# A change to a kernel

A Trainium2 kernel in raw Bass. Each change is traced through the code before it is run; then its result is given, and at the end why.

## The inputs

From the reference program:

~~~python
kernel_name = 'mk_audio_tower_d1_tok_audfeat2048_r4_e97e9c'
~~~

The reference program's inputs, by name, type and shape:

~~~text
x: float32 [128, 375, 512]
L0_attn_Wq: float32 [512, 512]
L0_attn_Wk: float32 [128, 512]
L0_attn_Wv: float32 [128, 512]
L0_attn_Wo: float32 [512, 512]
L0_ffn_gate_w: float32 [512, 8]
L0_ffn_w1: float32 [8, 512, 448]
L0_ffn_w2: float32 [8, 448, 512]
L0_ffn_w3: float32 [8, 512, 448]
L0_ffn_sw1: float32 [512, 448]
L0_ffn_sw2: float32 [448, 512]
L0_ffn_sw3: float32 [512, 448]
L0_ffn_expert_bias: float32 [8]
~~~

## The kernel

This version passes the check below. Parts that the changes do not touch are left out, as marked.

~~~python
from contextlib import ExitStack
import concourse.bass as bass
from concourse import mybir
F32 = mybir.dt.float32
F32R = mybir.dt.float32r
BF16 = mybir.dt.bfloat16
I32 = mybir.dt.int32
U32 = mybir.dt.uint32
ALU = mybir.AluOpType
ACT = mybir.ActivationFunctionType
AX = mybir.AxisListType
P = 128
# ... lines 13 to 17 left out
    def __init__(self, sem, per=1, batches=None):
        self.sem, self.per, self.batches = sem, per, batches
    def at(self, batch, k=None):
        j, off = batch
        if self.batches and isinstance(j, int) and 2 * j + off >= self.batches:
            j, off, k = 0, self.batches - 1, None
        value = 2 * self.per * j + (self.per * off + (self.per if k is None else k))
        return max(value, 0) if isinstance(value, int) else value
class DmaSignal:
    def __init__(self, even, odd, per=1):
        self.sems, self.per = (even, odd), per
    def of(self, batch):
        return self.sems[batch[1] % 2]
    def at(self, batch):
        value = 16 * self.per * batch[0] + 16 * self.per * (batch[1] // 2 + 1)
        return max(value, 0) if isinstance(value, int) else value
def back(batch, k):
    return (batch[0], batch[1] - k)
def audio_tower(nc, x, wq, wk, wv, wo, gate_w, w1, w2, w3, sw1, sw2, sw3, expert_bias, cos, sin, out):
    NB, C3, D = x.shape
    C = C3 // 3
    E, _, HID = w1.shape
    HD = 64
    NH = wq.shape[0] // HD
    NKV = wk.shape[0] // HD
    G = NH // NKV
    QKV = (NH + 2 * NKV) * HD
    QK = (NH + NKV) * HD
    KC = D // P
    HC = 4
    HW = HID // HC
    HG = HID + E
# ... lines 50 to 57 left out
    VW = HD + 1
# ... lines 59 to 62 left out
    with ExitStack() as ctx:
# ... lines 64 to 71 left out
        ps = ctx.enter_context(nc.psum_tensor("ps", [P, 8, 512], F32))
# ... lines 73 to 77 left out
        wqkv = resident("wqkv", [P, KC, QKV])
        woT = resident("woT", [P, KC, D])
        w1g = resident("w1g", [P, KC, HG])
        w3s = resident("w3s", [P, KC, HID])
        w2s = resident("w2s", [P, HC, D])
        TAIL = HID - 3 * P
# ... lines 84 to 95 left out
        vaug = sbuf("vaug", [P, NKV, VW], F32, tower)
        vT = [sbuf(f"vT_{part}", [P, KC, C], F32R, tower) for part in ("high", "low")]
        with ExitStack() as c0:
            s_raw, s_const, s_const2, s_pe, s_hi, s_lo, s_set, s_empty = (
                c0.enter_context(nc.semaphore(n)) for n in
# ... lines 101 to 116 left out
            with nc.Block() as block:
# ... lines 118 to 157 left out
                def _(dve):
# ... lines 159 to 162 left out
                    nc.vector.memset(vaug[:, :, HD:VW], 1.0).then_inc(s_set, 1)
                    dve.wait_ge(s_const2, 2)
                    nc.vector.tensor_copy(tri[:], trif[:]).then_inc(s_set, 1)
                    for n, (_, w, col) in enumerate(jobs):
                        dve.wait_ge(s_hi, n + 1)
                        nc.vector.tensor_tensor(w[1][:, :, col:col + P],
                                                ps[:, n % 2, :].rearrange("p (k m) -> p k m", k=KC),
                                                w[0][:, :, col:col + P].bitcast(F32), ALU.subtract).then_inc(s_lo, 1)
                    for n, (raw, w) in enumerate(direct):
                        dve.wait_ge(s_hi, len(jobs) + n + 1)
                        if n < 2:
                            nc.vector.tensor_tensor(w[1][:], raw[:], w[0][:].bitcast(F32), ALU.subtract).then_inc(s_lo, 1)
# ... lines 175 to 177 left out
                    nc.vector.tensor_tensor(w2s[1][0:TAIL, 3, :], raw_2[0:TAIL, 3, :],
                                            w2s[0][0:TAIL, 3, :].bitcast(F32), ALU.subtract).then_inc(s_lo, 1)
                @block.tensor
                def _(pe):
                    pe.wait_ge(s_raw, 16 * N_LOADS)
                    pe.wait_ge(s_const2, 2)
                    for n, (src, _, _) in enumerate(jobs):
                        if n >= 2:
                            pe.wait_ge(s_lo, n - 1)
                        for k in range(KC):
                            last = nc.tensor.transpose(ps[:, n % 2, k * P:(k + 1) * P], src[:, k * P:(k + 1) * P],
                                                       ident[:])
                        last.then_inc(s_pe, 1)
                @block.scalar
                def _(act):
                    for n, (_, w, col) in enumerate(jobs):
                        act.wait_ge(s_pe, n + 1)
                        nc.scalar.activation(w[0][:, :, col:col + P],
                                             ps[:, n % 2, :].rearrange("p (k m) -> p k m", k=KC),
                                             ACT.Copy).then_inc(s_hi, 1)
                    act.wait_ge(s_raw, 16 * N_LOADS)
                    for raw, w in direct:
                        nc.scalar.activation(w[0][:], raw[:], ACT.Copy).then_inc(s_hi, 1)
# ... lines 201 to 214 left out
        st2, ag2 = one("st2", [P, 6]), one("ag2", [P, 2])
        ve1, rs1 = one("ve1", [P, 1]), one("rs1", [P, 1])
        ve2, rs2 = one("ve2", [P, 1]), one("rs2", [P, 1])
        xn = one("xn", [P, D])
        xT = parts("xT", [P, KC, P])
        rc = one("rc", [P, QK])
        rsn = one("rsn", [P, QK])
        qkT = parts("qkT", [P, NH // 2 + 1, C])
        prob = one("prob", [P, NKV, G * C])
        rden = one("rden", [P, NH])
        attn = one("attn", [P, NH, HD])
        aT = parts("aT", [P, KC, P])
        h2 = pair("h2", [P, D])
        y = pair("y", [P, D])
        yT = parts("yT", [P, KC, P])
# ... lines 230 to 232 left out
        hT = parts("hT", [P, HC, P])
        h3 = pair("h3", [P, D])
# ... lines 235 to 244 left out
        x_in, h3_out, y_out = (dma_signal(n) for n in ("x_in", "h3_out", "y_out"))
        scattered = dma_signal("scattered", 2)
        wo_ps, xT_ps, vT_ps, eT_ps = signal("wo_ps"), signal("xT_ps"), signal("vT_ps"), signal("eT_ps", KC)
        q_ps, yT_ps, kv_ps = signal("q_ps"), signal("yT_ps"), signal("kv_ps")
        up_ps, qk_ps, rT_ps, hT_ps = signal("up_ps", 2), signal("qk_ps", KC), signal("rT_ps"), signal("hT_ps")
        s_ps, o_ps, pv_ps, aT_ps = signal("s_ps", 2), signal("o_ps"), signal("pv_ps", 2), signal("aT_ps")
        rank_ps, dn_ps = signal("rank_ps"), signal("dn_ps")
        xT_hi, vT_hi, yT_hi, v_sb, th_sb = (signal(n) for n in ("xT_hi", "vT_hi", "yT_hi", "v_sb", "th_sb"))
        ex_sb, e_sb, qkT_hi, hT_hi = signal("ex_sb"), signal("e_sb", KC), signal("qkT_hi"), signal("hT_hi")
        tanh_sb, p_sb = signal("tanh_sb", 2), signal("p_sb", 2)
        aT_hi, qk_hi, e_hi, vT_sb = signal("aT_hi"), signal("qk_hi"), signal("e_hi", KC), signal("vT_sb")
        e_norm = signal("e_norm", KC)
        h_sb, st1_sb, ag1_sb, xn_sb = signal("h_sb"), signal("st1_sb"), signal("ag1_sb"), signal("xn_sb")
        h2_sb, st2_sb, ag2_sb, y_sb = signal("h2_sb"), signal("st2_sb"), signal("ag2_sb"), signal("y_sb")
        xT_lo, max_sb, yT_lo = signal("xT_lo"), signal("max_sb", KC), signal("yT_lo")
        rope_sb, nl_sb, ga_sb, gb_sb = signal("rope_sb", 3), signal("nl_sb"), signal("ga_sb"), signal("gb_sb")
        qkT_lo, hT_lo, pick, m16_sb = signal("qkT_lo"), signal("hT_lo"), signal("pick", 12), signal("m16_sb")
        rden_sb, attn_sb, rz_sb = signal("rden_sb", 2), signal("attn_sb", 2), signal("rz_sb")
        e_lo = signal("e_lo", KC)
        h3_sb, aT_lo, place = signal("h3_sb"), signal("aT_lo"), signal("place", 5)
        qk_lo, rope_add, vT_lo, x_scaled = signal("qk_lo"), signal("rope_add"), signal("vT_lo"), signal("x_scaled")
        ve1_sb, rs1_sb, ve2_sb, rs2_sb = signal("ve1_sb"), signal("rs1_sb"), signal("ve2_sb"), signal("rs2_sb")
        past = sem("past")
        def alone(eng):
            eng.sem_inc(past, 1)
        def product(pe, dst, lhs, rhs, rows, c0, c1, lo, at):
            for i, (a, b) in enumerate(PASSES):
                if i == 2:
                    pe.wait_ge(lo, at)
                for k in range(KC):
                    last = nc.tensor.matmul(dst, lhs[a][:rows, k, 0:C], rhs[b][:rows, k, c0:c1],
                                            start=(k == 0 and i == 0), stop=(k == KC - 1 and i == 2))
            return last
# ... lines 278 to 285 left out
            for n in range(NB - 2, NB + LAG):
                static(n)
        QS = 1.0 / float(C) ** 0.25
        RANKS = D - 2 * E
# ... lines 290 to 295 stand in the diff
                def rows_of(table, batch):
                    row0 = C * (2 * batch[0] + batch[1])
                    return table[row0:row0 + C, :] if isinstance(row0, int) else table[bass.ds(row0, C), :]
                def load(b):
                    sp.wait_ge(qk_lo.sem, qk_lo.at(back(b, 2)))
                    sp.wait_ge(vT_ps.sem, vT_ps.at(back(b, 2)))
                    alone(sp)
                    n = 2 * b[0] + b[1]
                    src = x[n] if isinstance(n, int) else x[bass.ds(n, 1)].rearrange("o c d -> (o c) d")
                    sp.dma_start(X[b[1] % 2][0:C, :, :],
                                 src.rearrange("(a c) d -> c a d", a=3)).then_inc(x_in.of(b), 16)
                def step(t, has, n):
# ... lines 308 to 312 left out
                    if has(2):
                        sp.wait_ge(y_sb.sem, y_sb.at(f))
                        alone(sp)
                        sp.dma_start(rows_of(normed, f), y[f[1] % 2][0:C, :]).then_inc(y_out.of(f), 16)
                    if has(3):
                        sp.wait_ge(h3_sb.sem, h3_sb.at(g))
                        alone(sp)
                        sp.dma_start(rows_of(out, g), h3[g[1] % 2][0:C, :]).then_inc(h3_out.of(g), 16)
                each_step(sp, step)
                for b in ((0, NB - 2), (0, NB - 1)):
                    sp.wait_ge(h3_out.of(b), h3_out.at(b))
                    sp.wait_ge(y_out.of(b), y_out.at(b))
            @block.tensor
            def _(pe):
                def turn(bank, src):
                    for k in range(KC):
                        last = nc.tensor.transpose(ps[:, bank, k * C:(k + 1) * C], src[0:C, k * P:(k + 1) * P],
                                                   ident[0:C, 0:C])
                    return last
                def step(t, has, n):
                    a, f, g = back(t, 1), back(t, 2), back(t, 3)
                    p, pf = t[1] % 2, f[1] % 2
                    def down_part(k, part, c=0, last=False):
                        return nc.tensor.matmul(ps[0:C, 6, :], hT[c][:, k, 0:C], w2s[part][:, k, 0:D],
                                                start=(k == 0 and part == 0 and c == 0), stop=last)
                    def scores(i):
                        if i == 0:
                            pe.wait_ge(qk_hi.sem, qk_hi.at(t))
                            pe.wait_ge(qk_lo.sem, qk_lo.at(t))
                            pe.wait_ge(e_lo.sem, e_lo.at(a))
# ... lines 343 to 347 left out
                        for n_, (b, c) in enumerate(PASSES):
                            last = nc.tensor.matmul(ps[:, (i + 1) % 2, :], qk[b][0:C, 0, i * P:(i + 1) * P],
                                                    qk[c][0:C, 1, :], start=(n_ == 0), stop=(n_ == 2))
                        last.then_inc(qk_ps.sem, 1)
                    def turn_weights(j):
                        if j == 0:
                            pe.wait_ge(e_norm.sem, e_norm.at(t))
                        elif j == 2:
                            pe.wait_ge(attn_sb.sem, attn_sb.at(f))
                        elif j == 3:
                            pe.wait_ge(e_lo.sem, e_lo.at(t, 2))
                        for i in range(KC):
                            last = nc.tensor.transpose(ps[:, E_BANK[j], i * P:(i + 1) * P], e[:, i, j * P:(j + 1) * P],
                                                       ident[:])
                        last.then_inc(eT_ps.sem, 1)
                    def blend(j, c, b):
                        return nc.tensor.matmul(ps[0:C, 0, :], vT[b][:, j, :], e_cut[c][:, j, :],
                                                start=(j == 0 and b == 0 and c == 0), stop=(j == KC - 1 and c == 1))
                    def attend(kv):
                        pe.wait_ge(p_sb.sem, p_sb.at(f, kv + 1))
                        for j in range(G):
                            last = nc.tensor.matmul(ps[0:C, 7 - kv, j * VW:(j + 1) * VW],
                                                    prob[0:C, kv, j * C:(j + 1) * C], vaug[0:C, kv, :],
                                                    start=True, stop=True)
                        last.then_inc(pv_ps.sem, 1)
                    if has(0):
# ... lines 374 to 380 stand in the diff
                        scores(3)
                    if has(0):
                        pe.wait_ge(x_in.of(t), x_in.at(t))
                        pe.wait_ge(qkT_lo.sem, qkT_lo.at(f))
                        for k in range(KC):
                            last = nc.tensor.transpose(ps[:, 2, k * C:(k + 1) * C],
                                                       X[p][0:C, 2, k * P:(k + 1) * P], ident[0:C, 0:C])
                        last.then_inc(vT_ps.sem, 1)
                    if has(1):
                        pe.wait_ge(xn_sb.sem, xn_sb.at(a))
                        pe.wait_ge(place.sem, place.at(back(g, 1)))
                        turn(3, xn).then_inc(xT_ps.sem, 1)
                    if has(2):
                        pe.wait_ge(v_sb.sem, v_sb.at(f))
                        pe.wait_ge(gb_sb.sem, gb_sb.at(g))
                        attend(0)
# ... lines 397 to 405 stand in the diff
                        for k in range(3):
                            nc.tensor.transpose(ps[:, 2, k * C:(k + 1) * C], gb[0:C, k * P:(k + 1) * P],
                                                ident[0:C, 0:C])
                        nc.tensor.transpose(ps[0:TAIL, 2, 3 * C:4 * C], gb[0:C, 3 * P:HID],
                                            ident[0:C, 0:C]).then_inc(hT_ps.sem, 1)
                    if has(2):
                        pe.wait_ge(attn_sb.sem, attn_sb.at(f))
                        pe.wait_ge(xT_lo.sem, xT_lo.at(a))
                        turn(3, attn[:, :, :].rearrange("p a b -> p (a b)")).then_inc(aT_ps.sem, 1)
                    if has(0):
# ... lines 416 to 428 stand in the diff
                            for k in range(3):
                                down_part(k, part)
                        pe.wait_ge(hT_lo.sem, hT_lo.at(g))
                        for part in range(2):
                            down_part(3, part)
                        for k in range(3):
                            last = down_part(k, 0, c=1, last=(k == 2))
                        last.then_inc(dn_ps.sem, 1)
                        pe.wait_ge(m16_sb.sem, m16_sb.at(g))
                        pe.wait_ge(aT_lo.sem, aT_lo.at(f))
                        nc.tensor.matmul(ps[0:C, 3, RANKS:RANKS + E], tri[0:C, 0:C], m16[0:C, :],
                                         start=True, stop=True)
# ... lines 441 to 447 stand in the diff
                        pe.wait_ge(hT_lo.sem, hT_lo.at(g))
                        if has(0):
                            pe.wait_ge(vT_sb.sem, vT_sb.at(t))
                        for k in range(NH // 2 + 1):
                            last = nc.tensor.transpose(ps[:, 2 + k // 4, (k % 4) * C:(k % 4 + 1) * C],
# ... lines 453 to 489 stand in the diff
                def hi_part(dst, bank):
                    return nc.scalar.activation(dst[0][:, :, 0:C], ps[:, bank, 0:KC * C].rearrange("p (k c) -> p k c", k=KC),
                                                ACT.Copy)
                def round_scores(b):
                    act.wait_ge(x_in.of(b), x_in.at(b))
                    act.wait_ge(qk_ps.sem, qk_ps.at(back(b, 2)))
                    nc.scalar.activation(X[b[1] % 2][0:C, 0:2, :], X[b[1] % 2][0:C, 0:2, :], ACT.Copy,
                                         scale=QS).then_inc(x_scaled.sem, 1)
                    act.wait_ge(x_scaled.sem, x_scaled.at(b))
                    nc.scalar.activation(qk_high[b[1] % 2][0:C, :, :], X[b[1] % 2][0:C, 0:2, :],
                                         ACT.Copy).then_inc(qk_hi.sem, 1)
                def step(t, has, n):
# ... lines 502 to 509 left out
                        nc.scalar.activation(e[:, i, :], ps[:, (i + 1) % 2, :], ACT.Exp,
                                             bias=negmax[:, i:i + 1],
                                             accum_out=total[:, i:i + 1]).then_inc(e_sb.sem, 1)
                    def weights_hi(j):
                        act.wait_ge(eT_ps.sem, eT_ps.at(t, j + 1))
# ... lines 515 to 525 stand in the diff
                        act.wait_ge(up_ps.sem, up_ps.at(g, 1))
                        act.wait_ge(ga_sb.sem, ga_sb.at(back(g, 1)))
                        nc.scalar.activation(th[0:C, :], ps[0:C, 6, 0:HID], ACT.Tanh, scale=0.5).then_inc(th_sb.sem, 1)
                        act.wait_ge(nl_sb.sem, nl_sb.at(g))
                        act.wait_ge(pick.sem, pick.at(back(g, 1)))
                        nc.scalar.activation(ex[0:C, :], ps[0:C, 6, HID:HG], ACT.Exp, bias=nl[0:C, :],
                                             accum_out=se[0:C, :]).then_inc(ex_sb.sem, 1)
# ... lines 533 to 538 stand in the diff
                        act.wait_ge(kv_ps.sem, kv_ps.at(f))
                        hi_part(xT, 3).then_inc(xT_hi.sem, 1)
                    if has(0):
                        weights(3)
                        act.wait_ge(vT_ps.sem, vT_ps.at(t))
                        act.wait_ge(vT_lo.sem, vT_lo.at(a))
                        nc.scalar.activation(vT_full[:, :, :], ps[:, 2, 0:KC * C].rearrange("p (k c) -> p k c", k=KC),
                                             ACT.Copy).then_inc(vT_sb.sem, 1)
                        act.wait_ge(rz_sb.sem, rz_sb.at(t))
# ... lines 548 to 557 stand in the diff
                        nc.scalar.activation(hT[0][:, 0:3, 0:C], ps[:, 2, 0:3 * C].rearrange("p (k c) -> p k c", k=3),
# ... lines 559 to 573 stand in the diff
                    if has(-1):
# ... lines 575 to 598 stand in the diff
                def lo_part(dst, bank):
                    return nc.vector.tensor_tensor(dst[1][:, :, 0:C], ps[:, bank, 0:KC * C].rearrange(
                        "p (k c) -> p k c", k=KC), dst[0][:, :, 0:C].bitcast(F32), ALU.subtract)
                def step(t, has, n):
                    a, f, g = back(t, 1), back(t, 2), back(t, 3)
                    pa, pf, pg = a[1] % 2, f[1] % 2, g[1] % 2
# ... lines 605 to 610 left out
                    def weights_lo(j):
                        dve.wait_ge(e_hi.sem, e_hi.at(t, j + 1))
                        dve.wait_ge(o_ps.sem, o_ps.at(a))
                        nc.vector.tensor_tensor(e_cut[1][:, j, :], ps[:, E_BANK[j], :], e_cut[0][:, j, :].bitcast(F32),
                                                ALU.subtract).then_inc(e_lo.sem, 1)
                    def normalise(kv):
                        dve.wait_ge(pv_ps.sem, pv_ps.at(f, kv + 1))
                        av = ps[0:C, 7 - kv, 0:G * VW].rearrange("p (j d) -> p j d", j=G)
                        rd_v = rden[0:C, kv * G:(kv + 1) * G]
                        nc.vector.reciprocal(rd_v, av[:, :, HD]).then_inc(rden_sb.sem, 1)
                        dve.wait_ge(rden_sb.sem, rden_sb.at(f, kv + 1))
                        dve.wait_ge(aT_ps.sem, aT_ps.at(g))
                        nc.vector.tensor_tensor(attn[0:C, kv * G:(kv + 1) * G, :], av[:, :, 0:HD],
                                                rd_v[:, :, None].to_broadcast([C, G, HD]),
                                                ALU.mult).then_inc(attn_sb.sem, 1)
# ... lines 626 to 632 left out
                    if has(1):
# ... lines 634 to 636 left out
                        alone(dve)
                        nc.vector.bn_aggr(ag1[0:C, :], st1[0:C, :]).then_inc(ag1_sb.sem, 1)
                    if has(3):
                        dve.wait_ge(th_sb.sem, th_sb.at(g))
                        dve.wait_ge(pick.sem, pick.at(back(g, 1)))
                        nc.vector.tensor_reduce(nl[0:C, :], ps[0:C, 6, HID:HG], AX.X, ALU.max,
# ... lines 643 to 645 left out
                    if has(1):
                        dve.wait_ge(rs1_sb.sem, rs1_sb.at(a))
                        dve.wait_ge(xT_ps.sem, xT_ps.at(f))
                        nc.vector.tensor_scalar(xn[0:C, :], h[pa][0:C, :], ag1[0:C, 0:1], rs1[0:C, :],
                                                ALU.subtract, ALU.mult).then_inc(xn_sb.sem, 1)
                    if has(3):
                        dve.wait_ge(ex_sb.sem, ex_sb.at(g))
                        nc.vector.scalar_tensor_tensor(ga[0:C, :], th[0:C, :], 1.0, ps[0:C, 6, 0:HID],
                                                       ALU.add, ALU.mult).then_inc(ga_sb.sem, 1)
                        dve.wait_ge(ga_sb.sem, ga_sb.at(g))
                        dve.wait_ge(up_ps.sem, up_ps.at(g))
                        dve.wait_ge(hT_ps.sem, hT_ps.at(back(g, 1)))
                        nc.vector.scalar_tensor_tensor(gb[0:C, :], ga[0:C, :], 0.5, ps[0:C, 7, 0:HID],
                                                       ALU.mult, ALU.mult).then_inc(gb_sb.sem, 1)
                    if has(0):
                        maxima(1)
                    if has(3):
                        dve.wait_ge(place.sem, place.at(back(g, 1)))
                        chosen(nc.vector.reciprocal(rse[0:C, :], se[0:C, :]))
                        chosen(nc.vector.tensor_scalar(sc[0:C, :], ex[0:C, :], rse[0:C, :], None, ALU.mult))
                        chosen(nc.vector.tensor_tensor(met[0:C, :], sc[0:C, :], bias_t[0:C, :], ALU.add))
                        alone(dve)
                        chosen(nc.vector.max(v8[0:C, :], met[0:C, :]))
                    if has(1):
                        dve.wait_ge(xT_hi.sem, xT_hi.at(a))
                        lo_part(xT, 3).then_inc(xT_lo.sem, 1)
# ... lines 672 to 678 left out
                    if has(3):
                        alone(dve)
                        chosen(nc.vector.max_index(i8[0:C, :], v8[0:C, :], met[0:C, :]))
                        chosen(nc.vector.tensor_copy(i2[0:C, :], i8[0:C, 0:2]))
                        for k in range(2):
                            chosen(nc.vector.tensor_scalar(oh[0:C, k, :], iota8[0:C, :], i2[0:C, k:k + 1], None,
                                                           ALU.is_equal))
# ... lines 686 to 709 stand in the diff
                        nc.vector.tensor_tensor(rc[0:C, :].rearrange("p (h d) -> p h d", h=heads),
                                                flat.rearrange("p (h d) -> p h d", h=heads),
                                                cos_t[0:C, None, :].to_broadcast([C, heads, HD]),
                                                ALU.mult).then_inc(rope_sb.sem, 1)
                        turned = rsn[0:C, :].rearrange("p (h s d) -> p h s d", h=heads, s=2)
                        for s in range(2):
                            sines = sin_t[0:C, None, s * (HD // 2):(s + 1) * (HD // 2)]
                            nc.vector.tensor_tensor(turned[:, :, s, :], halves[:, :, 1 - s, :],
# ... lines 718 to 723 stand in the diff
                        dve.wait_ge(h2_sb.sem, h2_sb.at(f))
                        nc.vector.bn_stats(st2[0:C, :], h2[pf][0:C, :]).then_inc(st2_sb.sem, 1)
                        dve.wait_ge(st2_sb.sem, st2_sb.at(f))
# ... lines 727 to 750 stand in the diff
                            chosen(nc.vector.scalar_tensor_tensor(junk[0:C, :], sc[0:C, :], 1.0, oh[0:C, k, :],
                                                                  ALU.mult, ALU.mult, accum_out=entry[k][pg][0:C, 1:2]))
                        chosen(nc.vector.tensor_scalar(tokf[:], tokf[:], float(C), None, ALU.add))
                        for k in range(2):
# ... lines 755 to 762 stand in the diff
                        placed(nc.vector.tensor_tensor(base[:, :], ps[:, 3, RANKS + E:RANKS + 2 * E], base[:, :], ALU.add), 2)
                        for k in range(2):
                            placed(nc.vector.scalar_tensor_tensor(junk[0:C, :], posb[0:C, :], 1.0, oh[0:C, k, :],
                                                                  ALU.mult, ALU.mult, accum_out=slotf[0:C, k:k + 1]), 3 + k)
                        placed(nc.vector.tensor_copy(slot[pg][0:C, :], slotf[0:C, :]), 5)
                each_step(dve, step)
            @block.gpsimd
            def _(pool):
                last_entry = pool.to_reg(REGIONS - 1)
                def rstd(b, aggr, ve, rs, aggr_sb, ve_done, rs_done, rs_used):
                    pool.wait_ge(aggr_sb.sem, aggr_sb.at(b))
                    pool.wait_ge(rs_used.sem, rs_used.at(back(b, 1)))
                    alone(pool)
                    nc.gpsimd.tensor_scalar(ve[0:C, :], aggr[0:C, 1:2], EPS, None, ALU.add).then_inc(ve_done.sem, 1)
                    pool.wait_ge(ve_done.sem, ve_done.at(b))
                    alone(pool)
                    nc.gpsimd.tensor_tensor(out=rs[0:C, :], in0=ve[0:C, :], in1=mhalf[0:C, :],
                                            op=ALU.pow).then_inc(rs_done.sem, 1)
                def cut_scores(b):
# ... lines 782 to 784 left out
                    alone(pool)
                    nc.gpsimd.tensor_tensor(out=qk_low[0:C, :, :], in0=X[q][0:C, 0:2, :],
                                            in1=qk_high[q][0:C, :, :].bitcast(F32),
                                            op=ALU.subtract).then_inc(qk_lo.sem, 1)
                def step(t, has, n):
                    a, f, g = back(t, 1), back(t, 2), back(t, 3)
                    if n == 0:
# ... lines 792 to 797 stand in the diff
                        alone(pool)
# ... lines 799 to 810 stand in the diff
                        if has(2):
                            pool.wait_ge(y_sb.sem, y_sb.at(f))
                            alone(pool)
                        cut_scores(back(t, -1))
                    if has(3):
                        pool.wait_ge(pick.sem, pick.at(g))
                        pool.wait_ge(place.sem, place.at(g))
                        alone(pool)
                        for k in range(2):
                            nc.gpsimd.indirect_dma_start(
                                routed, bass.IndirectOffsetOnAxis(ap=slot[g[1] % 2][0:C, k:k + 1], axis=0),
                                entry[k][g[1] % 2][0:C, :], None, bounds_check=last_entry,
                                oob_is_err=False).then_inc(scattered.of(g), 16)
                each_step(pool, step)
                for b in ((0, NB - 2), (0, NB - 1)):
                    pool.wait_ge(scattered.of(b), scattered.at(b))
# ... lines 827 to 831 left out
        with ExitStack() as c1:
# ... lines 833 to 841 left out
            with nc.Block() as block:
# ... lines 843 to 849 left out
                def _(dve):
# ... lines 851 to 856 left out
                    then(nc.vector.tensor_tensor(groups[:], base[0:1, :], skip[:], ALU.subtract))
                    then(nc.vector.tensor_scalar(groups[:], groups[:], float(P - 1), None, ALU.add))
# ... lines 859 to 862 left out
                    then(nc.vector.tensor_scalar(groups[:], groups[:], float(GROUP_TILES - 1),
                                                 float((1 << THIRD) // GROUP_TILES + 1), ALU.add, ALU.mult))
# ... lines 865 to 882 left out
        with ExitStack() as c2:
# ... lines 884 to 886 left out
            FULL = 3
            TAIL = HID - FULL * P
# ... lines 889 to 912 left out
            rT_ps, u_ps, d_ps = tiles("t_rT_ps"), tiles("t_u_ps", 2), tiles("t_d_ps")
# ... lines 914 to 936 left out
            with nc.Block() as block:
                @block.sync
                def _(sp):
                    def at(table, group):
                        n = 2 * group[0] + group[1]
                        return table[0:1, n:n + 1] if isinstance(n, int) else table[0:1, bass.ds(n, 1)]
                    def fetch_entries(group):
# ... lines 944 to 951 left out
                        sp.dma_start(entries[group[1] % 2][:], routed[bass.ds(row, GROUP), :].rearrange(
                            "(p i) c -> p i c", p=P)).then_inc(entries_in.of(group), 16)
                    def fetch_weights(group):
# ... lines 955 to 957 left out
                        sp.dma_start(raws[0][:], w1[bass.ds(ex, 1)].rearrange(
                            "o (k p) h -> p (o k) h", p=P)).then_inc(w_in[0].of(group), 16)
# ... lines 960 to 962 left out
                        sp.dma_start(raws[1][:, :, 0:TAIL], third[:, :, FULL * P:HID]).then_inc(w_in[1].of(group), 16)
                        sp.dma_start(raws[1][:, :, TAIL:HID], third[:, :, 0:FULL * P]).then_inc(w_in[1].of(group), 16)
# ... lines 965 to 967 left out
                        sp.dma_start(raws[2][:, 0:FULL, :], second[:, 0:FULL * P, :].rearrange(
                            "o (k p) h -> p (o k) h", p=P)).then_inc(w_in[2].of(group), 16)
# ... lines 970 to 984 left out
                def _(pe):
                    def turn_rows(group, i):
# ... lines 987 to 989 left out
                        for k in range(KC):
                            last = nc.tensor.transpose(ps[:, i % 2, k * P:(k + 1) * P],
                                                       rows[i][:, k * P:(k + 1) * P], ident[:])
                        last.then_inc(rT_ps.sem, 1)
# ... lines 994 to 1049 left out
                def _(act):
                    def split_up(group, n):
                        act.wait_ge(w_in[n].of(group), w_in[n].at(group))
                        act.wait_ge(u_ps.sem, u_ps.at(block_of(back(group, 2), FULL)))
                        nc.scalar.activation(W13[group[1] % 2][0][:, :, n * HID:(n + 1) * HID], raws[n][:],
                                             ACT.Copy).then_inc(w_hi[n].sem, 1)
                    def split_down(group):
                        act.wait_ge(w_in[2].of(group), w_in[2].at(group))
                        act.wait_ge(d_ps.sem, d_ps.at(tile_of(back(group, 2), T - 1)))
                        nc.scalar.activation(W2[group[1] % 2][0][:], raws[2][:], ACT.Copy).then_inc(w_hi[2].sem, 1)
# ... lines 1060 to 1063 left out
                    def rows_hi(group, i):
                        act.wait_ge(rT_ps.sem, rT_ps.at(tile_of(group, i)))
                        nc.scalar.activation(rT[0][:, :, i * P:(i + 1) * P], ps[:, i % 2, :].rearrange(
                            "p (k c) -> p k c", k=KC), ACT.Copy).then_inc(rT_hi.sem, 1)
# ... lines 1068 to 1073 left out
                    def inner_hi(group, c, n=P):
                        act.wait_ge(gb_sb.sem, gb_sb.at(block_of(group, c)))
                        nc.scalar.activation(uT[0][0:n, c, :], gb[c % 2][0:n, :], ACT.Copy).then_inc(uT_hi.sem, 1)
                    def work(group, first, left):
# ... lines 1078 to 1102 left out
                        nc.scalar.activation(vb[0:TAIL, :], ps[TAIL:P, 4, 0:GROUP], ACT.Copy).then_inc(vb_sb.sem, 1)
# ... lines 1104 to 1271 left out
~~~

## The check

Each version is built for the chip and then run in the instruction-level simulator with its race detector on. The run must end, and the outputs must be finite and agree with the reference within bounds. A version can fail by a data race, a semaphore race, a deadlock, NaN or inf, wrong values, a read of memory that it has not written, or a refusal by the build. The simulator fills memory that was never written with NaN and refuses most reads of bytes that still belong to an earlier tile. The race detector takes semaphore waits and drains, with what follows from them, as order. Queue order serves between TensorE's matmuls and transposes, except in the row-tile case below; on another engine it does not order a compute instruction's write after an earlier compute instruction's read, whatever the distance. It also counts as data races, when nothing orders them, two engines on one PSUM bank and 32-partition quadrant, reads included; two matmuls from different row tiles of one tiling mode into one bank and quadrant; and two Pool instructions in which different Q7 cores both read or both write the same 16 partitions, the cores being counted from each operand's start partition. A wait on an engine's compute instruction covers its earlier compute instructions. Most reads of SBUF or PSUM bytes last written under another tensor's name are refused, padding included.

## Change 1, to the kernel above

~~~diff
--- before.py
+++ after.py
@@ -290,6 +290,7 @@
         CAPF = 50.0
         TANH = 1.0 / (16.0 * CAPF)
         E_BANK = (0, 1, 6, 1)
+        S_BANK = (5, 4)
         with nc.Block() as block:
             @block.sync
             def _(sp):
@@ -374,7 +375,7 @@
                         scores(0)
                         scores(1)
                     if has(3):
-                        pe.wait_ge(tanh_sb.sem, tanh_sb.at(f))
+                        pe.wait_ge(h2_sb.sem, h2_sb.at(g))
                         product(pe, ps[0:C, 7, 0:HID], yT, w3s, P, 0, HID, yT_lo.sem, yT_lo.at(g)).then_inc(up_ps.sem, 1)
                     if has(0):
                         scores(2)
@@ -397,9 +398,12 @@
                         pe.wait_ge(ga_sb.sem, ga_sb.at(g))
                         attend(1)
                     if has(1):
-                        pe.wait_ge(yT_lo.sem, yT_lo.at(g))
+                        pe.wait_ge(tanh_sb.sem, tanh_sb.at(f))
                         pe.wait_ge(xT_hi.sem, xT_hi.at(a))
                         product(pe, ps[0:C, 4, :], xT, wqkv, P, 0, D, xT_lo.sem, xT_lo.at(a)).then_inc(q_ps.sem, 1)
+                    if has(1):
+                        pe.wait_ge(tanh_sb.sem, tanh_sb.at(f))
+                        product(pe, ps[0:C, 5, 0:QKV - D], xT, wqkv, P, D, QKV, xT_lo.sem, xT_lo.at(a)).then_inc(kv_ps.sem, 1)
                     if has(3):
                         pe.wait_ge(gb_sb.sem, gb_sb.at(g))
                         pe.wait_ge(vT_sb.sem, vT_sb.at(t))
@@ -416,13 +420,11 @@
                         turn_weights(0)
                         turn_weights(1)
                         turn_weights(2)
-                    if has(1):
-                        pe.wait_ge(tanh_sb.sem, tanh_sb.at(f))
-                        product(pe, ps[0:C, 5, 0:QKV - D], xT, wqkv, P, D, QKV, xT_lo.sem, xT_lo.at(a)).then_inc(kv_ps.sem, 1)
                     if has(2):
                         pe.wait_ge(aT_hi.sem, aT_hi.at(f))
                         product(pe, ps[0:C, 7, :], aT, woT, P, 0, D, aT_lo.sem, aT_lo.at(f)).then_inc(wo_ps.sem, 1)
                     if has(3):
+                        pe.wait_ge(attn_sb.sem, attn_sb.at(f))
                         pe.wait_ge(e_lo.sem, e_lo.at(t, 3))
                         pe.wait_ge(hT_hi.sem, hT_hi.at(g))
                         for part in range(2):
@@ -441,7 +443,17 @@
                         nc.tensor.matmul(ps[:, 3, RANKS + E:RANKS + 2 * E], ones16[0:C, :], m16[0:C, :],
                                          start=True, stop=True).then_inc(rank_ps.sem, 1)
                     if has(0):
+                        pe.wait_ge(vT_lo.sem, vT_lo.at(t))
+                        pe.wait_ge(e_lo.sem, e_lo.at(t, 1))
+                        for j in range(3):
+                            pe.wait_ge(e_hi.sem, e_hi.at(t, j + 1))
+                            for b in range(2):
+                                blend(j, 0, b)
                         turn_weights(3)
+                    if has(2):
+                        pe.wait_ge(y_sb.sem, y_sb.at(f))
+                        pe.wait_ge(rope_sb.sem, rope_sb.at(a))
+                        turn(4, y[pf]).then_inc(yT_ps.sem, 1)
                     if has(1):
                         pe.wait_ge(rope_add.sem, rope_add.at(a))
                         pe.wait_ge(aT_lo.sem, aT_lo.at(f))
@@ -453,37 +465,32 @@
                                                        rc[0:C, k * P:(k + 1) * P], ident[0:C, 0:C])
                         last.then_inc(rT_ps.sem, 1)
                     if has(0):
-                        pe.wait_ge(vT_lo.sem, vT_lo.at(t))
-                        pe.wait_ge(e_lo.sem, e_lo.at(t, 1))
-                        for j in range(KC):
-                            pe.wait_ge(e_hi.sem, e_hi.at(t, j + 1))
-                            for b in range(2):
-                                blend(j, 0, b)
-                    if has(2):
-                        pe.wait_ge(y_sb.sem, y_sb.at(f))
-                        pe.wait_ge(rope_sb.sem, rope_sb.at(a))
-                        turn(4, y[pf]).then_inc(yT_ps.sem, 1)
+                        pe.wait_ge(e_lo.sem, e_lo.at(t, 3))
+                        for j in range(3):
+                            blend(j, 1, 0)
+                        pe.wait_ge(e_hi.sem, e_hi.at(t, KC))
+                        for b in range(2):
+                            blend(3, 0, b)
+                        for j in range(3, KC):
+                            pe.wait_ge(e_lo.sem, e_lo.at(t, j + 1))
+                            last = blend(j, 1, 0)
+                        last.then_inc(o_ps.sem, 1)
+                    if has(2):
+                        pe.wait_ge(yT_hi.sem, yT_hi.at(f))
+                        pe.wait_ge(h3_sb.sem, h3_sb.at(g))
+                        product(pe, ps[0:C, 6, 0:HG], yT, w1g, P, 0, HG, yT_lo.sem, yT_lo.at(f)).then_inc(up_ps.sem, 1)
                     if has(1):
                         pe.wait_ge(qkT_lo.sem, qkT_lo.at(a))
                         pe.wait_ge(v_sb.sem, v_sb.at(a))
                         pe.wait_ge(rope_sb.sem, rope_sb.at(a))
-                        pe.wait_ge(h2_sb.sem, h2_sb.at(f))
+                        pe.wait_ge(yT_lo.sem, yT_lo.at(f))
                         for kv in range(NKV):
                             r = slice(kv * HD, (kv + 1) * HD)
                             for i, (b, c) in enumerate(PASSES):
-                                last = nc.tensor.matmul(ps[0:C, 5 + 2 * kv, 0:G * C], qkT[b][r, NH // 2, :],
+                                last = nc.tensor.matmul(ps[0:C, S_BANK[kv], 0:G * C], qkT[b][r, NH // 2, :],
                                                         qkT[c][r, 0:G, :].rearrange("p a b -> p (a b)"),
                                                         start=(i == 0), stop=(i == 2))
                             last.then_inc(s_ps.sem, 1)
-                    if has(0):
-                        for j in range(KC):
-                            pe.wait_ge(e_lo.sem, e_lo.at(t, j + 1))
-                            last = blend(j, 1, 0)
-                        last.then_inc(o_ps.sem, 1)
-                    if has(2):
-                        pe.wait_ge(yT_hi.sem, yT_hi.at(f))
-                        pe.wait_ge(h3_sb.sem, h3_sb.at(g))
-                        product(pe, ps[0:C, 6, 0:HG], yT, w1g, P, 0, HG, yT_lo.sem, yT_lo.at(f)).then_inc(up_ps.sem, 1)
                 each_step(pe, step)
             @block.scalar
             def _(act):
@@ -515,11 +522,11 @@
                         act.wait_ge(o_ps.sem, o_ps.at(a))
                         nc.scalar.activation(e_cut[0][:, j, :], ps[:, E_BANK[j], :], ACT.Copy).then_inc(e_hi.sem, 1)
                     def soften(kv):
-                        act.wait_ge(s_ps.sem, s_ps.at(a, kv + 1))
-                        act.wait_ge(pv_ps.sem, pv_ps.at(f))
-                        nc.scalar.activation(prob[0:C, kv, :], ps[0:C, 5 + 2 * kv, 0:G * C], ACT.Tanh,
+                        act.wait_ge(s_ps.sem, s_ps.at(f, kv + 1))
+                        act.wait_ge(pv_ps.sem, pv_ps.at(g))
+                        nc.scalar.activation(prob[0:C, kv, :], ps[0:C, S_BANK[kv], 0:G * C], ACT.Tanh,
                                              scale=TANH).then_inc(tanh_sb.sem, 1)
-                        act.wait_ge(tanh_sb.sem, tanh_sb.at(a, kv + 1))
+                        act.wait_ge(tanh_sb.sem, tanh_sb.at(f, kv + 1))
                         nc.scalar.activation(prob[0:C, kv, :], prob[0:C, kv, :], ACT.Exp,
                                              scale=CAPF).then_inc(p_sb.sem, 1)
                     if has(3):
@@ -533,6 +540,10 @@
                     if has(0):
                         weights(0)
                         weights(1)
+                    if has(2):
+                        soften(0)
+                        soften(1)
+                    if has(0):
                         weights(2)
                     if has(1):
                         act.wait_ge(xT_ps.sem, xT_ps.at(a))
@@ -548,10 +559,19 @@
                         for i in range(KC):
                             nc.scalar.activation(e[:, i, :], e[:, i, :], ACT.Copy,
                                                  scale=rz[:, i:i + 1]).then_inc(e_norm.sem, 1)
+                    if has(1):
+                        act.wait_ge(kv_ps.sem, kv_ps.at(a))
+                        act.wait_ge(pv_ps.sem, pv_ps.at(f))
+                        nc.scalar.activation(vaug[0:C, :, 0:HD], ps[0:C, 5, QK - D:QKV - D].rearrange(
+                            "p (g d) -> p g d", g=NKV), ACT.Copy).then_inc(v_sb.sem, 1)
                     if has(2):
                         act.wait_ge(aT_ps.sem, aT_ps.at(f))
                         act.wait_ge(wo_ps.sem, wo_ps.at(g))
                         hi_part(aT, 3).then_inc(aT_hi.sem, 1)
+                    if has(0):
+                        weights_hi(0)
+                        weights_hi(1)
+                        weights_hi(2)
                     if has(3):
                         act.wait_ge(hT_ps.sem, hT_ps.at(g))
                         act.wait_ge(dn_ps.sem, dn_ps.at(back(g, 1)))
@@ -559,15 +579,7 @@
                                              ACT.Copy)
                         nc.scalar.activation(hT[0][0:TAIL, 3, 0:C], ps[0:TAIL, 2, 3 * C:4 * C],
                                              ACT.Copy).then_inc(hT_hi.sem, 1)
-                    if has(1):
-                        act.wait_ge(kv_ps.sem, kv_ps.at(a))
-                        act.wait_ge(pv_ps.sem, pv_ps.at(f))
-                        nc.scalar.activation(vaug[0:C, :, 0:HD], ps[0:C, 5, QK - D:QKV - D].rearrange(
-                            "p (g d) -> p g d", g=NKV), ACT.Copy).then_inc(v_sb.sem, 1)
-                    if has(0):
-                        weights_hi(0)
-                        weights_hi(1)
-                        weights_hi(2)
+                    if has(0):
                         act.wait_ge(vT_sb.sem, vT_sb.at(t))
                         act.wait_ge(o_ps.sem, o_ps.at(a))
                         nc.scalar.activation(vT[0][:, :, :], vT_full[:, :, :], ACT.Copy).then_inc(vT_hi.sem, 1)
@@ -575,24 +587,20 @@
                         round_scores(back(t, -1))
                     if has(0):
                         weights_hi(3)
+                    if has(2):
+                        act.wait_ge(yT_ps.sem, yT_ps.at(f))
+                        act.wait_ge(up_ps.sem, up_ps.at(g))
+                        hi_part(yT, 4).then_inc(yT_hi.sem, 1)
                     if has(1):
                         act.wait_ge(rT_ps.sem, rT_ps.at(a))
                         act.wait_ge(s_ps.sem, s_ps.at(f))
                         nc.scalar.activation(qkT[0][:, 0:4, :], ps[:, 2, 0:4 * C].rearrange("p (k c) -> p k c", k=4),
                                              ACT.Copy)
                         nc.scalar.activation(qkT[0][:, 4, :], ps[:, 3, 0:C], ACT.Copy).then_inc(qkT_hi.sem, 1)
-                    if has(2):
-                        act.wait_ge(yT_ps.sem, yT_ps.at(f))
-                        act.wait_ge(up_ps.sem, up_ps.at(g))
-                        hi_part(yT, 4).then_inc(yT_hi.sem, 1)
-                    if has(1):
-                        soften(0)
                     if has(0):
                         act.wait_ge(o_ps.sem, o_ps.at(t))
                         act.wait_ge(h2_sb.sem, h2_sb.at(f))
                         nc.scalar.activation(h[p][0:C, :], ps[0:C, 0, :], ACT.Copy).then_inc(h_sb.sem, 1)
-                    if has(1):
-                        soften(1)
                 each_step(act, step)
             @block.vector
             def _(dve):
@@ -686,24 +694,9 @@
                         dve.wait_ge(rank_ps.sem, rank_ps.at(back(g, 1)))
                         nc.vector.tensor_tensor(m16[0:C, :], oh[0:C, 0, :], oh[0:C, 1, :],
                                                 ALU.add).then_inc(m16_sb.sem, 1)
-                    if has(2):
-                        dve.wait_ge(aT_hi.sem, aT_hi.at(f))
-                        lo_part(aT, 3).then_inc(aT_lo.sem, 1)
-                    if has(3):
-                        dve.wait_ge(hT_hi.sem, hT_hi.at(g))
-                        nc.vector.tensor_tensor(hT[1][:, 0:3, 0:C],
-                                                ps[:, 2, 0:3 * C].rearrange("p (k c) -> p k c", k=3),
-                                                hT[0][:, 0:3, 0:C].bitcast(F32), ALU.subtract)
-                        nc.vector.tensor_tensor(hT[0][TAIL:P, 3, 0:C], ps[0:TAIL, 2, 3 * C:4 * C],
-                                                hT[0][0:TAIL, 3, 0:C].bitcast(F32),
-                                                ALU.subtract).then_inc(hT_lo.sem, 1)
-                    if has(0):
-                        weights_lo(0)
-                        weights_lo(1)
-                        weights_lo(2)
                     if has(1):
                         dve.wait_ge(rT_ps.sem, rT_ps.at(f))
-                        dve.wait_ge(v_sb.sem, v_sb.at(a))
+                        dve.wait_ge(kv_ps.sem, kv_ps.at(a))
                         heads = QK // HD
                         flat = ps[0:C, 4:6, :].rearrange("p a b -> p (a b)")[:, 0:QK]
                         halves = flat.rearrange("p (h s d) -> p h s d", h=heads, s=2)
@@ -718,6 +711,21 @@
                                                     sines.to_broadcast([C, heads, HD // 2]),
                                                     ALU.mult).then_inc(rope_sb.sem, 1)
                     if has(2):
+                        dve.wait_ge(aT_hi.sem, aT_hi.at(f))
+                        lo_part(aT, 3).then_inc(aT_lo.sem, 1)
+                    if has(0):
+                        weights_lo(0)
+                        weights_lo(1)
+                        weights_lo(2)
+                    if has(3):
+                        dve.wait_ge(hT_hi.sem, hT_hi.at(g))
+                        nc.vector.tensor_tensor(hT[1][:, 0:3, 0:C],
+                                                ps[:, 2, 0:3 * C].rearrange("p (k c) -> p k c", k=3),
+                                                hT[0][:, 0:3, 0:C].bitcast(F32), ALU.subtract)
+                        nc.vector.tensor_tensor(hT[0][TAIL:P, 3, 0:C], ps[0:TAIL, 2, 3 * C:4 * C],
+                                                hT[0][0:TAIL, 3, 0:C].bitcast(F32),
+                                                ALU.subtract).then_inc(hT_lo.sem, 1)
+                    if has(2):
                         dve.wait_ge(wo_ps.sem, wo_ps.at(f))
                         nc.vector.tensor_tensor(h2[pf][0:C, :], ps[0:C, 7, :], h[pf][0:C, :],
                                                 ALU.add).then_inc(h2_sb.sem, 1)
@@ -727,24 +735,6 @@
                         dve.wait_ge(y_sb.sem, y_sb.at(g))
                         alone(dve)
                         nc.vector.bn_aggr(ag2[0:C, :], st2[0:C, :]).then_inc(ag2_sb.sem, 1)
-                    if has(0):
-                        weights_lo(3)
-                    if has(2):
-                        dve.wait_ge(rs2_sb.sem, rs2_sb.at(f))
-                        dve.wait_ge(y_out.of(back(f, 2)), y_out.at(back(f, 2)))
-                        nc.vector.tensor_scalar(y[pf][0:C, :], h2[pf][0:C, :], ag2[0:C, 0:1], rs2[0:C, :],
-                                                ALU.subtract, ALU.mult).then_inc(y_sb.sem, 1)
-                    if has(1):
-                        dve.wait_ge(qkT_hi.sem, qkT_hi.at(a))
-                        nc.vector.tensor_tensor(qkT[1][:, 0:4, :], ps[:, 2, 0:4 * C].rearrange("p (k c) -> p k c", k=4),
-                                                qkT[0][:, 0:4, :].bitcast(F32), ALU.subtract)
-                        nc.vector.tensor_tensor(qkT[1][:, 4, :], ps[:, 3, 0:C], qkT[0][:, 4, :].bitcast(F32),
-                                                ALU.subtract).then_inc(qkT_lo.sem, 1)
-                    if has(3):
-                        dve.wait_ge(dn_ps.sem, dn_ps.at(g))
-                        dve.wait_ge(h3_out.of(back(g, 2)), h3_out.at(back(g, 2)))
-                        nc.vector.tensor_tensor(h3[pg][0:C, :], ps[0:C, 6, :], h2[pg][0:C, :],
-                                                ALU.add).then_inc(h3_sb.sem, 1)
                     if has(3):
                         dve.wait_ge(scattered.of(back(g, 2)), scattered.at(back(g, 2)))
                         for k in range(2):
@@ -755,8 +745,26 @@
                             last = nc.vector.tensor_copy(entry[k][pg][0:C, 0:1].bitcast(I32), tokf[0:C, :])
                         chosen(last)
                     if has(2):
+                        dve.wait_ge(rs2_sb.sem, rs2_sb.at(f))
+                        dve.wait_ge(y_out.of(back(f, 2)), y_out.at(back(f, 2)))
+                        nc.vector.tensor_scalar(y[pf][0:C, :], h2[pf][0:C, :], ag2[0:C, 0:1], rs2[0:C, :],
+                                                ALU.subtract, ALU.mult).then_inc(y_sb.sem, 1)
+                    if has(3):
+                        dve.wait_ge(dn_ps.sem, dn_ps.at(g))
+                        dve.wait_ge(h3_out.of(back(g, 2)), h3_out.at(back(g, 2)))
+                        nc.vector.tensor_tensor(h3[pg][0:C, :], ps[0:C, 6, :], h2[pg][0:C, :],
+                                                ALU.add).then_inc(h3_sb.sem, 1)
+                    if has(0):
+                        weights_lo(3)
+                    if has(2):
                         dve.wait_ge(yT_hi.sem, yT_hi.at(f))
                         lo_part(yT, 4).then_inc(yT_lo.sem, 1)
+                    if has(1):
+                        dve.wait_ge(qkT_hi.sem, qkT_hi.at(a))
+                        nc.vector.tensor_tensor(qkT[1][:, 0:4, :], ps[:, 2, 0:4 * C].rearrange("p (k c) -> p k c", k=4),
+                                                qkT[0][:, 0:4, :].bitcast(F32), ALU.subtract)
+                        nc.vector.tensor_tensor(qkT[1][:, 4, :], ps[:, 3, 0:C], qkT[0][:, 4, :].bitcast(F32),
+                                                ALU.subtract).then_inc(qkT_lo.sem, 1)
                     if has(3):
                         dve.wait_ge(rank_ps.sem, rank_ps.at(g))
                         placed(nc.vector.tensor_tensor(posb[0:C, :], ps[0:C, 3, RANKS:RANKS + E], base[0:C, :], ALU.add), 1)
@@ -792,6 +800,12 @@
                         cut_scores(t)
                     if has(1):
                         rstd(a, ag1, ve1, rs1, ag1_sb, ve1_sb, rs1_sb, xn_sb)
+                    if has(1):
+                        pool.wait_ge(rope_sb.sem, rope_sb.at(a))
+                        pool.wait_ge(rT_ps.sem, rT_ps.at(f))
+                        alone(pool)
+                        nc.gpsimd.tensor_tensor(out=rc[0:C, :], in0=rc[0:C, :], in1=rsn[0:C, :],
+                                                op=ALU.add).then_inc(rope_add.sem, 1)
                     if has(0):
                         pool.wait_ge(vT_hi.sem, vT_hi.at(t))
                         pool.wait_ge(o_ps.sem, o_ps.at(a))
@@ -799,12 +813,6 @@
                         nc.gpsimd.tensor_tensor(out=vT[1][:, :, 0:C], in0=vT_full[:, :, :],
                                                 in1=vT[0][:, :, 0:C].bitcast(F32),
                                                 op=ALU.subtract).then_inc(vT_lo.sem, 1)
-                    if has(1):
-                        pool.wait_ge(rope_sb.sem, rope_sb.at(a))
-                        pool.wait_ge(rT_ps.sem, rT_ps.at(f))
-                        alone(pool)
-                        nc.gpsimd.tensor_tensor(out=rc[0:C, :], in0=rc[0:C, :], in1=rsn[0:C, :],
-                                                op=ALU.add).then_inc(rope_add.sem, 1)
                     if has(2):
                         rstd(f, ag2, ve2, rs2, ag2_sb, ve2_sb, rs2_sb, y_sb)
                     if has(-1):
~~~

### Trace

1. Hunks in order.
 - `S_BANK = (5, 4)`: the tower's score banks, formerly 5 and 7.
 - PE, `up_ps` second half: bank 7 now gated by `h2_sb.at(g)`.
 - PE, q and kv products: adjacent, banks 4 and 5, both gated by `tanh_sb.at(f)`; the old kv block is removed.
 - PE, down product: adds `attn_sb.at(f)`, bank 6.
 - PE, blends: split into j<3 high, later j<3 low, then j=3; bank 0.
 - PE, `turn(4, y[pf])`: moved before the rope transposes. The w1g product moves before the S matmuls, which now wait `yT_lo.at(f)`.
 - ACT, `soften`: moved one step later (`s_ps.at(f)`, `pv_ps.at(g)`), after `weights(1)`.
 - ACT, `v_sb` copy moved before `aT_hi`; `weights_hi(0..2)` before `hT_hi`; `yT_hi` before `qkT_hi`.
 - DVE, rope: moved earlier, and its wait changes from `v_sb.at(a)` to `kv_ps.at(a)`. aT_lo, weights_lo, hT_lo, y, h3, yT_lo and qkT_lo are reordered.
 - Pool: `rope_add` moved before `vT_lo`.

2. Do the delayed softens keep their buffers? S of batch b is written at the end of the step in which b is a. In the next step b is f, and ACT waits `s_ps.at(f, kv + 1)`: 1, then 2 for batch 0. `prob` is overwritten after `pv_ps.at(g)`, the previous attend. PE's `attend(kv)` waits `p_sb.at(f, kv + 1)`. ACT reaches soften after `weights(1)`, whose scores PE issued earlier in the step. Later q and kv writes to banks 4 and 5 wait `tanh_sb.at(f)`, which with per 2 counts both kv parts. Closed for both banks.

3. Is bank 7 safe? The w3s product follows `h2_sb.at(g)`, the last read of bank 7 in the preceding step. Then `attend(0)` waits `gb_sb.at(g)`, whose instruction read `ps[0:C, 7, 0:HID]`. The wo product needs `aT_hi`, which follows `aT_ps`, and that transpose follows `attn_sb.at(f)`. No S matmul remains in bank 7. Closed by `attn_sb.at(f)`.

4. Are banks 0, 1 and 6 safe? Blend starts after `e_lo.at(t, 1)`, so bank 0's transposed weights have been read by both ACT and DVE. `turn_weights(3)` waits `e_lo.at(t, 2)` before reusing bank 1. The down product waits `e_lo.at(t, 3)`, covering `E_BANK[2] == 6`. The w1g product waits `h3_sb.at(g)`, so the down result has been read. The blend flags are still right: only (j=0,b=0,c=0) starts, and the final `blend(3, 1, 0)` stops; every low pair is behind an `e_lo` wait. Closed.

5. Banks 4 and 5 in sequence within one step, with a middle step as the example:
 - ACT softens f from banks 5 and 4.
 - PE writes q in 4 and kv in 5, and increments `kv_ps`.
 - ACT reads v from bank 5, and DVE ropes banks 4 and 5.
 - PE writes y's transpose to 4 after `rope_sb.at(a)`.
 - PE writes S to 5 and 4 after `v_sb.at(a)`, `rope_sb.at(a)` and `yT_lo.at(f)`.

 PE against either reader is ordered. Are the two readers ordered against each other?

6. Extents. One bank holds 512 fp32. The q product fills `ps[0:C, 4, :]` with columns 0 to D, so D is 512; attn `[P, NH, HD]` is turned into KC blocks of 128, so NH is 8. QK is therefore 512 + 64·NKV, which exceeds 512. `flat = ps[0:C, 4:6, :]...[:, 0:QK]` reaches into bank 5 for columns 0 to 64·NKV (0 to 128 with the two attend banks). ACT reads `ps[0:C, 5, QK - D:QKV - D]`, the following columns of the same bank on the same partitions. The columns are disjoint, but bank and quadrants are shared. The Trainium skill's PSUM page says that ScalarE and VectorE on one bank × quadrant collide even when both read and even at disjoint columns; the check counts this as a race.

7. Is there an indirect order from ACT's v copy to rope? DVE's printed waits directly before rope are `rT_ps.at(f)`, an earlier step's, and `kv_ps.at(a)`. The preceding m16 waits on rank work. Earlier in the step DVE observes ACT through `th_sb`, `ex_sb` and `xT_hi`, all issued before the v copy. The first ACT results issued after the v copy are `aT_hi.at(f)`, `e_hi.at(t, ·)` and `hT_hi.at(g)`, whose DVE waits now stand after rope. PE cannot carry the order either: before `kv_ps` it waits on softens and xT, not on `v_sb.at(a)`. Lines 672 to 678 are left out, but the chain from rz to `e_norm` runs on ACT before the v copy, so even a wait on those would not cover it. None supplies the order.

8. Is there an order the other way, rope before the copy? ACT waits `kv_ps.at(a)` and `pv_ps.at(f)`; before it, `rz_sb.at(t)`. None of these names `rope_sb.at(a)`. `rz_sb` is needed for `e_norm` and the DVE work for it is not printed, so could that work follow rope? In this step rope is followed by aT_lo, weights_lo, hT_lo, h2, entry, y, h3, the last of the weights, yT_lo, qkT_lo and the place work. These are visible in the diff and the printed kernel, and no rz write appears there. PE's `attend` is issued before the kv product, hence before rope. No reverse order exists.

9. First trip with has(1): a is batch 0, `kv_ps.at(a)` is 1, and `pv_ps.at(f)` clamps to 0 or less. After PE's one increment of `kv_ps`, both readers are free as soon as their own queues arrive. The same pair recurs in a middle trip and in the last one. In the new order nothing stands in for the removed wait `dve.wait_ge(v_sb.sem, v_sb.at(a))`. The suspicion stands.

10. Could a deadlock come first? Rope needs kv; kv needs xT and softens. Pool's `rope_add` needs rope and a previous `rT_ps`, then `vT_lo` needs ACT's `vT_hi`, which comes after `hT_hi`. The hT transposes precede PE's turn_weights. Pool's rstd for f follows, giving y, so PE's `turn(4, y[pf])` can run. weights_lo(3) follows h3, whose `dn_ps` PE has already issued; then ACT gives `yT_hi`, DVE yT_lo, and PE rT, blends, w1g and S. No cycle appears. `rc` is protected by `rT_ps.at(f)` before DVE rewrites it, and Pool's add touches SBUF only.

11. Weighing: the banks written by PE close, as do the soften delay and the queue order. The remaining fault is ACT's v copy and DVE's rope reading bank 5 with no order between them, present in every has(1) step. Both are released by the same `kv_ps` increment. The forecast is a data race through a PSUM bank conflict.

Verdict before the run: it fails with a data race (chance of passing: 6 in 100).

### Result

The version failed with a data race.

~~~text
PsumBankConflict: PSUM bank conflict (core 0): Activation READ(ps) and the earlier DVE READ(ps) both use PSUM bank 5, partitions 0-31, and nothing orders them: the earlier instruction is DVE instruction #42 and engine Activation is only synchronized with DVE instructions through #39.
Prior Instruction I-3473 : DVE TensorTensor out=[dt.float32@rsn_set+32:[[640, 125], [64, 10], [1, 32]]] in=[dt.float32@ps_set+2048:[[4096, 125], [64, 10], [1, 32]], dt.float32@sin_t_set+32:[[64, 125], [0, 10], [1, 32]]] op=AluOpType.mult  update:S[rope_sb]++1
Current Instruction I-2611 : ACT Activation wait:S[pv_ps]>=0 out=[dt.float32@vaug_set:[[130, 125], [65, 2], [1, 64]]] in=[dt.float32@ps_set+2688:[[4096, 125], [1, 128]], 0, 1, 0] func=ActivationFunctionType.Copy  update:S[v_sb]++1
~~~

## Trying a fix

Steps 6 to 9 found this fault. The DVE `rsn` multiply starts at `ps_set+2048`; ten heads of stride 64 make 640 columns, ending at bank 5 column 127. The Activation copy into `vaug` starts at 2688, bank 5 column 128. Its wait `pv_ps>=0` matches step 9's first trip.

~~~diff
--- before.py
+++ after.py
@@ -697,5 +697,5 @@
                     if has(1):
                         dve.wait_ge(rT_ps.sem, rT_ps.at(f))
-                        dve.wait_ge(kv_ps.sem, kv_ps.at(a))
+                        dve.wait_ge(v_sb.sem, v_sb.at(a))
                         heads = QK // HD
                         flat = ps[0:C, 4:6, :].rearrange("p a b -> p (a b)")[:, 0:QK]
~~~

`v_sb.at(a)` puts every rope read after the copy, and the copy itself waits for `kv_ps.at(a)`, so the products stay covered. The risk is a cycle: ACT reaches the copy through `rz_sb.at(t)` and `pv_ps.at(f)`, whose printed or likely sources stand before rope, while `aT_hi` and `hT_hi` come after the copy. The moved bank waits look closed; a fault hidden behind the first message remains the smaller risk. Chance of passing: 88 in 100.

The patched version passed the check.

The pass bears out the missing order between the two readers; the patched version was not run on a chip. The patch cures the fault and gives up the overlap of rope with the copy. "ending at bank 5 column 127" fits rope as a whole; the named multiply ends at column 95, since it reads 32 of each 64. The forecast guessed at `rz_sb`'s left-out source. An `act.wait_ge(rope_sb.sem, rope_sb.at(a))` before the copy looks possible.

## Why change 1 failed

Before the change, DVE's wait on `v_sb` ordered the copy before rope; PE's `kv_ps` increment releases both readers.

The deciding rule is in the check and the Trainium skill's PSUM page: two engines on one bank and quadrant collide, reads included. That page measured ScalarE-read against VectorE-read raising the error, mostly with wrong data, so on a chip the failing version goes wrong where the two overlap (not run for this kernel).

The trace in hindsight. The forecast was right. Step 6 found the shared bank, and steps 7 and 8 decided it by finding no order in either direction.

Step 9 is slightly false: "clamps to 0 or less". For f = (0, -1) the arithmetic is 2·2·0 + (2·(-1) + 2) = 0, and `max(value, 0)` never goes below 0.

Step 7 leaned on left-out lines ("even a wait on those would not cover it"), and step 8 on the unprinted rz work; the missing order reported by the message settles both for this pair. Step 10 found no deadlock, and the patched version, whose wait before rope is stricter than the one that step weighed, ran to its end.

To carry over. When a wait on one reader's result is replaced by a wait on the producer, check whether it also kept ScalarE and VectorE apart on a PSUM bank and quadrant, even where both only read disjoint columns.
